# A change to a kernel

A Trainium2 kernel in Tile for eight cores. Each change is traced through the code before it is run; then its result is given, and at the end why.

## The inputs

From the reference program:

~~~python
kernel_name = 'mk_recurrent_d1_jaxref_r4_1e742a'
~~~

The reference program's inputs, by name, type and shape, before any split over the cores:

~~~text
L0_attn_hidden_states: bfloat16 [8, 512, 256]
L0_attn_Wq: bfloat16 [256, 256]
L0_attn_bq: bfloat16 [256]
L0_attn_Wk: bfloat16 [256, 256]
L0_attn_bk: bfloat16 [256]
L0_attn_Wv: bfloat16 [256, 256]
L0_attn_bv: bfloat16 [256]
L0_attn_dist_emb: bfloat16 [511, 16]
L0_attn_Wo: bfloat16 [256, 256]
L0_attn_bo: bfloat16 [256]
L0_attn_ln_gamma: bfloat16 [256]
L0_attn_ln_beta: bfloat16 [256]
L0_ffn_g1: bfloat16 [256]
L0_ffn_be1: bfloat16 [256]
L0_ffn_mix_w: bfloat16 [256, 256]
L0_ffn_mix_b: bfloat16 [256]
L0_ffn_g2: bfloat16 [256]
L0_ffn_be2: bfloat16 [256]
L0_ffn_router_w: bfloat16 [256, 8]
L0_ffn_w1: bfloat16 [8, 256, 1024]
L0_ffn_b1: bfloat16 [8, 1024]
L0_ffn_w2: bfloat16 [8, 1024, 256]
L0_ffn_b2: bfloat16 [8, 256]
~~~

## The kernel

This version passes the check below.

~~~python
import concourse.bass as bass
from concourse import mybir
BF = mybir.dt.bfloat16
F32 = mybir.dt.float32
ALU = mybir.AluOpType
ACT = mybir.ActivationFunctionType
PSUM = bass.MemoryType.PSUM
DRAM = bass.MemoryType.DRAM
S, E, H, D = 512, 256, 16, 16
NE, F = 8, 1024
TT = S // 128
NB, BS = 23, 64
NSLOT = 1536
I32 = mybir.dt.int32
PE = mybir.EngineType.PE
def input_shard_spec():
    return {"L0_attn_hidden_states": (("core_a", "core_b", "hbm"), None, None)}
def kernel(tc, ins, outs):
    nc = tc.nc
    out = outs[0]
    I = {k.replace("L0_attn_", "").replace("L0_ffn_", "f_"): v for k, v in ins.items()}
    ctx = []
    def pool(name, bufs=1, **kw):
        p = tc.tile_pool(name=name, bufs=bufs, **kw)
        v = p.__enter__()
        ctx.append(p)
        return v
    cst = pool("cst")
    wk = pool("wk", 2)
    att = pool("att")
    sm = pool("sm", 4)
    dr = pool("dr", space=DRAM)
    rt = pool("rt")
    up = pool("up", 2)
    qbp = pool("qbp", 2)
    tmp_cm = tc.tile_pool(name="tmp", bufs=1)
    tmp = tmp_cm.__enter__()
    x_sb = cst.tile([128, TT, E], BF, name="x_sb")
    for t in range(0, TT, 2):
        (nc.sync if t == 0 else nc.scalar).dma_start(out=x_sb[:, t:t + 2, :], in_=I["hidden_states"][0, 128 * t:128 * t + 256, :].rearrange("(t p) e -> p t e", p=128))
    ext = dr.tile([1040, 16], BF, name="ext")
    de = I["dist_emb"]
    nc.sync.dma_start(out=ext[256:767], in_=de[0:511])
    nc.sync.dma_start(out=ext[0:256], in_=de[255:511])
    nc.sync.dma_start(out=ext[767:1040], in_=de[510:511].to_broadcast([273, 16]))
    def load_w(nm, eng):
        t = cst.tile([128, 2, E], BF, name="w_" + nm)
        eng.dma_start(out=t[:], in_=I[nm].rearrange("(k p) e -> p k e", p=128))
        return t
    wkk = load_w("Wk", nc.scalar)
    wq = load_w("Wq", nc.scalar)
    b16, brow = {}, {}
    for nm in ("bk", "bq"):
        t = tmp.tile([16, 16], BF, name="b16" + nm)
        nc.sync.dma_start(out=t[:], in_=I[nm].rearrange("(h d) -> h d", d=16))
        b16[nm] = t
        t = tmp.tile([4, 2, 2, 32], BF, name="brow" + nm)
        for s in range(2):
            nc.sync.dma_start(out=t[:, s], in_=I[nm].rearrange("(u w c) -> w u c", u=2, c=32))
        brow[nm] = t
    L = tmp.tile([128, 8, 128], BF, name="L")
    v = ext[0:1024]
    nc.scalar.dma_start(out=L[:], in_=bass.AP(v.tensor, v.offset, [[16, 128], [2048, 8], [1, 128]]))
    wv = load_w("Wv", nc.sync)
    def load_bc(nm, eng):
        t = cst.tile([128, E], BF, name="bc_" + nm)
        eng.dma_start(out=t[:], in_=I[nm].rearrange("(o e) -> o e", o=1).to_broadcast([128, E]))
        return t
    bv = load_bc("bv", nc.sync)
    g1, be1 = [load_bc(n, nc.sync) for n in ("f_g1", "f_be1")]
    wmix = load_w("f_mix_w", nc.sync)
    mixb, g2, be2 = [load_bc(n, nc.sync) for n in ("f_mix_b", "f_g2", "f_be2")]
    rw = cst.tile([128, 2, NE], BF, name="rw")
    nc.sync.dma_start(out=rw[:], in_=I["f_router_w"].rearrange("(p k) e -> p k e", k=2))
    wo = load_w("Wo", nc.sync)
    bo, lng, lnb = [load_bc(n, nc.sync) for n in ("bo", "ln_gamma", "ln_beta")]
    b1n = cst.tile([NE, F], BF, name="b1n")
    nc.sync.dma_start(out=b1n[:], in_=I["f_b1"][:, :])
    b2n = cst.tile([NE, E], BF, name="b2n")
    nc.sync.dma_start(out=b2n[:], in_=I["f_b2"][:, :])
    w1 = cst.tile([128, NE, 2, F], BF, name="w1")
    w2 = cst.tile([128, NE, 8, E], BF, name="w2")
    for e in range(0, NE, 2):
        nc.sync.dma_start(out=w1[:, e:e + 2], in_=I["f_w1"][e:e + 2].rearrange("e (k p) f -> p e k f", p=128))
    for e in range(0, NE, 2):
        nc.sync.dma_start(out=w2[:, e:e + 2], in_=I["f_w2"][e:e + 2].rearrange("e (k p) d -> p e k d", p=128))
    ones = cst.tile([128, 128], BF, name="ones")
    nc.vector.memset(ones[:], 1.0)
    wz = {}
    for nm in ("bk", "bq"):
        z = tmp.tile([128, 2, H, 48], BF, name="wz" + nm)
        nc.vector.memset(z[:], 0.0)
        wz[nm] = z
    mhalf = cst.tile([128, 4], F32, name="mhalf")
    nc.vector.memset(mhalf[:], -0.5)
    ident = cst.tile([128, 128], BF, name="ident")
    nc.gpsimd.affine_select(out=ident[:], in_=ones[:], pattern=[[-1, 128]], compare_op=ALU.is_equal, fill=0.0, base=0, channel_multiplier=1)
    anti = tmp.tile([128, 128], BF, name="anti")
    nc.gpsimd.affine_select(out=anti[:], in_=ones[:], pattern=[[1, 128]], compare_op=ALU.is_equal, fill=0.0, base=-127, channel_multiplier=1)
    identf = cst.tile([128, 128], F32, name="identf")
    nc.vector.tensor_copy(identf[:], ident[:])
    onesx = tmp.tile([128, 8, 16], BF, name="onesx")
    nc.vector.memset(onesx[:], 1.0)
    def band(nm, step, base):
        m0 = tmp.tile([128, 8, 16], BF, name=nm + "0")
        nc.gpsimd.affine_select(out=m0[:], in_=onesx[:], pattern=[[step, 8], [0, 16]], compare_op=ALU.is_ge, fill=0.0, base=base, channel_multiplier=1)
        m1 = cst.tile([128, 8, 16], BF, name=nm)
        nc.gpsimd.affine_select(out=m1[:], in_=m0[:], pattern=[[-step, 8], [0, 16]], compare_op=ALU.is_ge, fill=0.0, base=15 - base, channel_multiplier=-1)
        return m1
    maskk = band("maskk", 16, -112)
    maskq = band("maskq", -16, 0)
    par = cst.tile([128, 2], F32, name="par")
    nc.vector.tensor_reduce(out=par[:], in_=maskq[:, :, 0].rearrange("p (a b) -> p b a", b=2), axis=mybir.AxisListType.X, op=ALU.add)
    psW = pool("psW", 2, space=PSUM)
    psS = pool("psS", 1, space=PSUM)
    psC = pool("psC", 1, space=PSUM)
    psM = pool("psM", 1, space=PSUM)
    def mbank():
        return psM.tile([128, 512], F32, name="psm")
    def wbank():
        return psW.tile([128, 512], F32, name="psw")
    def sbank(s):
        return psS.tile([128, 2, 64, 8], F32, name=f"sp{s}")
    def pow_mhalf(ap):
        nc.gpsimd.tensor_tensor(out=ap, in0=ap, in1=mhalf[:, 0:ap.shape[1]], op=ALU.pow)
    def stats(mv, src):
        st = sm.tile([128, 6], F32, name="st")
        nc.vector.bn_stats(out=st[:], in_=src)
        nc.vector.bn_aggr(out=mv, in_=st[:])
    def layernorm(dst, src, eps):
        mv = sm.tile([128, 2], F32, name="mv")
        stats(mv[:], src)
        rs = sm.tile([128, 1], F32, name="rs")
        nc.vector.tensor_scalar(out=rs[:], in0=mv[:, 1:2], scalar1=eps, scalar2=None, op0=ALU.add)
        pow_mhalf(rs[:])
        nc.vector.tensor_scalar(out=dst, in0=src, scalar1=mv[:, 0:1], scalar2=rs[:], op0=ALU.subtract, op1=ALU.mult)
    warm = mbank()
    for i in range(64):
        nc.tensor.matmul(warm[:, 0:128], lhsT=ones[:], rhs=ones[:], start=True, stop=True)
    acc = cst.tile([128, TT, E], F32, name="acc")
    sout = cst.tile([128, TT, E], F32, name="sout")
    xnb = tmp.tile([128, TT, E], BF, name="xnb")
    xnT = cst.tile([128, 2, S], BF, name="xnT")
    mv4 = cst.tile([128, TT, 2], F32, name="mv4")
    rs4 = cst.tile([128, TT], F32, name="rs4")
    for t in range(TT):
        stats(mv4[:, t, :], x_sb[:, t, :])
    nc.vector.tensor_scalar(out=rs4[:], in0=mv4[:, :, 1], scalar1=1e-5, scalar2=None, op0=ALU.add)
    pow_mhalf(rs4[:])
    for t in range(TT):
        nc.vector.tensor_scalar(out=xnb[:, t, :], in0=x_sb[:, t, :], scalar1=mv4[:, t, 0:1], scalar2=rs4[:, t:t + 1], op0=ALU.subtract, op1=ALU.mult)
    for k in range(2):
        ps = wbank()
        for t in range(TT):
            nc.tensor.matmul(ps[:, 128 * t:128 * t + 128], lhsT=xnb[:, t, 128 * k:128 * k + 128], rhs=ident[:], start=True, stop=True)
        nc.scalar.copy(xnT[:, k, :], ps[:])
    C, bias16, bcol = {}, {}, {}
    for nm, w in (("bk", wkk), ("bq", wq)):
        b16r = tmp.tile([16, 8, 16], BF, name="b16r" + nm)
        nc.vector.tensor_copy(b16r[:], b16[nm][:].unsqueeze(1).to_broadcast([16, 8, 16]))
        ps = mbank()
        nc.tensor.matmul(ps[:, 0:16], lhsT=b16r[:].rearrange("p i d -> p (i d)"), rhs=ident[0:16, 0:16], start=True, stop=True)
        nc.tensor.matmul(ps[:, 16:20], lhsT=brow[nm][:].rearrange("w s u c -> w (s u c)"), rhs=ident[0:4, 0:4], start=True, stop=True)
        t = tmp.tile([128, 20], F32, name="bias16" + nm)
        nc.vector.tensor_copy(t[:], ps[:, 0:20])
        bias16[nm] = t
    Qb, QB = {}, {}
    Kb = att.tile([128, 64, 8, 16], BF, name="Kb")
    for nm, w in (("bk", wkk), ("bq", wq)):
        for k in range(2):
            nc.vector.tensor_copy(wz[nm][:, k, :, 16:32], w[:, k].rearrange("p (h d) -> p h d", d=16))
    for nm in ("bk", "bq"):
        z = wz[nm]
        Cc = att.tile([128, 64, H], BF, name="C" + nm)
        for u in range(2):
            ps = sbank(u)
            pf = ps[:].rearrange("p u l h -> p (u l h)")
            for h in range(8):
                for k in range(2):
                    for j2 in range(2):
                        for g in range(4):
                            j = 2 * g + j2
                            if nm == "bk":
                                j = 7 - j
                            nc.tensor.matmul(pf[32 * g:32 * g + 32, 64 * h:64 * h + 64], lhsT=z[:, k, 8 * u + h, 16 - 16 * j2:48 - 16 * j2], rhs=xnT[:, k, j::8],
                                             start=(h == 0 and k == 0 and j2 == 0), stop=(h == 7 and k == 1 and j2 == 1), tile_position=(0, 32 * g))
            nc.vector.tensor_tensor(out=Cc[:, :, 8 * u:8 * u + 8], in0=pf[:, 0:512].rearrange("p (h a) -> p a h", a=64),
                                    in1=bias16[nm][:, 8 * u:8 * u + 8].unsqueeze(1).to_broadcast([128, 64, 8]), op=ALU.add)
        C[nm] = Cc
    def expand(nm, c, eng):
        Cc = C[nm]
        if nm == "bk":
            mask, dst = maskk, Kb[:, 16 * c:16 * c + 16]
        else:
            Qb[c] = qbp.tile([128, 16, 8, 16], BF, name="Qb")
            mask, dst = maskq, Qb[c][:]
        eng.tensor_tensor(out=dst,
                          in0=Cc[:, 16 * c:16 * c + 16].unsqueeze(2).to_broadcast([128, 16, 8, 16]),
                          in1=mask[:].unsqueeze(1).to_broadcast([128, 16, 8, 16]), op=ALU.mult)
    expand("bk", 0, nc.vector)
    expand("bq", 0, nc.vector)
    U = att.tile([128, 1024], BF, name="U")
    UR = att.tile([128, 1024], BF, name="UR")
    for T in range(0, 8, 2):
        ps = mbank()
        for q in range(2):
            nc.tensor.matmul(ps[:, 128 * q:128 * q + 128], lhsT=L[:, T + q, :], rhs=ident[:], start=True, stop=True)
            nc.tensor.matmul(ps[:, 384 - 128 * q:512 - 128 * q], lhsT=L[:, T + q, :], rhs=anti[:], start=True, stop=True)
        nc.scalar.copy(U[:, 128 * T:128 * T + 256], ps[:, 0:256])
        nc.scalar.copy(UR[:, 128 * (6 - T):128 * (6 - T) + 256], ps[:, 256:512])
    kT = att.tile([128, 4, S], BF, name="kT")
    pbias = cst.tile([128, 4, 2], F32, name="pbias")
    nc.vector.tensor_tensor(out=pbias[:], in0=bias16["bq"][:, 16:20].unsqueeze(2).to_broadcast([128, 4, 2]), in1=par[:].unsqueeze(1).to_broadcast([128, 4, 2]), op=ALU.mult)
    wp = {}
    for nm, w in (("bk", wkk), ("bq", wq)):
        p_ = cst.tile([128, 2, 4, 2, 2, 32], BF, name="wp" + nm)
        for k in range(2):
            for s in range(2):
                nc.gpsimd.tensor_copy(p_[:, k, :, s].rearrange("p w u c -> p u w c"), w[:, k].rearrange("p (u w c) -> p u w c", u=2, c=32))
        wp[nm] = p_
    for w in range(4):
        ps = wbank()
        for k in range(2):
            nc.tensor.matmul(ps[:], lhsT=wp["bk"][:, k, w].rearrange("p s u c -> p (s u c)"), rhs=xnT[:, k, :], start=(k == 0), stop=(k == 1))
        nc.scalar.activation(kT[:, w, :], ps[:], ACT.Identity, bias=bias16["bk"][:, 16 + w:17 + w], scale=1.0)
    def make_QB(a):
        QB[a] = qbp.tile([128, 4, 128, 2], BF, name="QB")
        ps = mbank()
        for w in range(4):
            for k in range(2):
                nc.tensor.matmul(ps[:, 128 * w:128 * w + 128], lhsT=wp["bq"][:, k, w].rearrange("p s u c -> p (s u c)"), rhs=xnT[:, k, 128 * a:128 * a + 128], start=(k == 0), stop=(k == 1))
        for e in range(2):
            nc.vector.scalar_tensor_tensor(out=QB[a][:, :, :, e], in0=ps[:].rearrange("p (w l) -> p w l", w=4), scalar=par[:, e:e + 1],
                                           in1=pbias[:, :, e:e + 1].to_broadcast([128, 4, 128]), op0=ALU.mult, op1=ALU.add)
    make_QB(0)
    V = att.tile([128, TT, H, 17], BF, name="V")
    nc.gpsimd.memset(V[:], 1.0)
    def make_v(t):
        ps = mbank()
        for k in range(2):
            nc.tensor.matmul(ps[:, 0:E], lhsT=xnT[:, k, 128 * t:128 * t + 128], rhs=wv[:, k, :], start=(k == 0), stop=(k == 1))
        nc.vector.tensor_tensor(out=V[:, t, :, 0:16], in0=ps[:, 0:E].rearrange("p (h d) -> p h d", d=16), in1=bv[:].rearrange("p (h d) -> p h d", d=16), op=ALU.add)
    for t in range(TT):
        nc.vector.tensor_scalar(out=acc[:, t, :], in0=x_sb[:, t, :], scalar1=mv4[:, t, 0:1], scalar2=rs4[:, t:t + 1], op0=ALU.subtract, op1=ALU.mult)
        nc.gpsimd.tensor_tensor(out=sout[:, t, :], in0=acc[:, t, :], in1=bo[:], op=ALU.add)
    n2b = cst.tile([128, TT, E], BF, name="n2b")
    comb = cst.tile([128, TT, NE], F32, name="comb")
    mka = cst.tile([128, TT, NE], F32, name="mka")
    rwf = cst.tile([128, 2, NE], F32, name="rwf")
    nc.gpsimd.tensor_copy(rwf[:], rw[:])
    rsn = cst.tile([128, TT], F32, name="rsn")
    nc.vector.tensor_tensor(out=rsn[:], in0=rs4[:], in1=rs4[:], op=ALU.mult)
    nc.vector.tensor_tensor(out=rsn[:], in0=rsn[:], in1=mv4[:, :, 1], op=ALU.mult)
    nc.vector.tensor_scalar(out=rsn[:], in0=rsn[:], scalar1=1e-5, scalar2=None, op0=ALU.add)
    pow_mhalf(rsn[:])
    def ffn_front(t):
        n1 = wk.tile([128, E], F32, name="n1")
        nc.vector.scalar_tensor_tensor(out=n1[:], in0=acc[:, t, :], scalar=rsn[:, t:t + 1], in1=g1[:], op0=ALU.mult, op1=ALU.mult)
        nc.vector.tensor_tensor(out=n1[:], in0=n1[:], in1=be1[:], op=ALU.add)
        n1b = wk.tile([128, E], BF, name="n1b")
        nc.vector.tensor_copy(n1b[:], n1[:])
        n1T = wk.tile([128, 2, 128], BF, name="n1T")
        ps = mbank()
        for k in range(2):
            nc.tensor.matmul(ps[:, 128 * k:128 * k + 128], lhsT=n1b[:, 128 * k:128 * k + 128], rhs=ident[:], start=True, stop=True)
        nc.vector.tensor_copy(n1T[:].rearrange("p k t -> p (k t)"), ps[:, 0:256])
        nc.gpsimd.tensor_tensor(out=n1[:], in0=n1[:], in1=acc[:, t, :], op=ALU.add)
        nc.gpsimd.tensor_tensor(out=n1[:], in0=n1[:], in1=mixb[:], op=ALU.add)
        ps = mbank()
        for k in range(2):
            nc.tensor.matmul(ps[:, 0:E], lhsT=n1T[:, k, :], rhs=wmix[:, k, :], start=(k == 0), stop=(k == 1))
        nc.vector.tensor_tensor(out=acc[:, t, :], in0=n1[:], in1=ps[:, 0:E], op=ALU.add)
        n2 = wk.tile([128, E], F32, name="n2")
        layernorm(n2[:], acc[:, t, :], 1e-5)
        nc.vector.tensor_tensor(out=n2[:], in0=n2[:], in1=g2[:], op=ALU.mult)
        nc.vector.tensor_tensor(out=n2[:], in0=n2[:], in1=be2[:], op=ALU.add)
        ps = mbank()
        for k in range(2):
            nc.tensor.matmul(ps[:, 128 * k:128 * k + 128], lhsT=n2[:, k::2], rhs=identf[:], start=True, stop=True)
        n2Tf = wk.tile([128, 2, 128], F32, name="n2Tf")
        nc.vector.tensor_copy(n2Tf[:].rearrange("p k t -> p (k t)"), ps[:, 0:256])
        nc.gpsimd.tensor_copy(n2b[:, t, :], n2[:])
        ps = mbank()
        for k in range(2):
            nc.tensor.matmul(ps[:, 0:NE], lhsT=n2Tf[:, k, :], rhs=rwf[:, k, :], start=(k == 0), stop=(k == 1))
        lg = sm.tile([128, NE], F32, name="lg")
        nc.vector.tensor_copy(lg[:], ps[:, 0:NE])
        m8 = sm.tile([128, 8], F32, name="m8")
        i8 = sm.tile([128, 8], mybir.dt.uint32, name="i8")
        nc.vector.max_with_indices(out_max=m8[:], out_indices=i8[:], in_=lg[:])
        i2 = sm.tile([128, 2], F32, name="i2")
        nc.vector.tensor_copy(i2[:], i8[:, 0:2])
        nm = sm.tile([128, 1], F32, name="nm")
        nc.vector.tensor_scalar(out=nm[:], in0=m8[:, 0:1], scalar1=-1.0, scalar2=None, op0=ALU.mult)
        ex = sm.tile([128, NE], F32, name="ex")
        sme = sm.tile([128, 1], F32, name="sme")
        nc.scalar.activation(ex[:], lg[:], ACT.Exp, bias=nm[:], scale=1.0, accum_out=sme[:])
        rse = sm.tile([128, 1], F32, name="rse")
        nc.vector.reciprocal(rse[:], sme[:])
        mk = sm.tile([128, NE], F32, name="mk")
        nc.vector.tensor_scalar(out=mk[:], in0=iota8[:], scalar1=i2[:, 0:1], scalar2=None, op0=ALU.is_equal)
        nc.vector.scalar_tensor_tensor(out=mka[:, t, :], in0=iota8[:], scalar=i2[:, 1:2], in1=mk[:], op0=ALU.is_equal, op1=ALU.add)
        nc.vector.scalar_tensor_tensor(out=comb[:, t, :], in0=ex[:], scalar=rse[:], in1=mka[:, t, :], op0=ALU.mult, op1=ALU.mult)
        cb = sm.tile([128, NE], BF, name="cb")
        nc.vector.tensor_copy(cb[:], comb[:, t, :])
        ps = mbank()
        nc.tensor.matmul(ps[0:NE, 0:128], lhsT=cb[:], rhs=ident[:], start=True, stop=True)
        cbT = sm.tile([NE, 128], BF, name="cbT")
        nc.vector.tensor_copy(cbT[:], ps[0:NE, 0:128])
        ps = mbank()
        nc.tensor.matmul(ps[:, 0:E], lhsT=cbT[:], rhs=b2n[:], start=True, stop=True)
        nc.vector.tensor_tensor(out=acc[:, t, :], in0=ps[:, 0:E], in1=acc[:, t, :], op=ALU.add)
    iot = cst.tile([128, 32], I32, name="iot")
    nc.gpsimd.iota(iot[:], pattern=[[1, 32]], base=0, channel_multiplier=0)
    iop = cst.tile([128, 1], I32, name="iop")
    nc.gpsimd.iota(iop[:], pattern=[[0, 1]], base=0, channel_multiplier=1)
    iotf = cst.tile([128, 32], F32, name="iotf")
    nc.gpsimd.tensor_copy(iotf[:], iot[:])
    iopf = cst.tile([128, 1], F32, name="iopf")
    nc.gpsimd.tensor_copy(iopf[:], iop[:])
    iota8 = iotf[:, 0:NE]
    iota64 = cst.tile([128, NE], F32, name="iota64")
    nc.gpsimd.tensor_scalar(out=iota64[:], in0=iota8, scalar1=float(BS), scalar2=None, op0=ALU.mult)
    tri = cst.tile([128, 128], BF, name="tri")
    nc.gpsimd.affine_select(out=tri[:], in_=ones[:], pattern=[[1, 128]], compare_op=ALU.is_ge, fill=0.0, base=-1, channel_multiplier=-1)
    ones8 = cst.tile([128, NE, NE], F32, name="ones8")
    nc.gpsimd.memset(ones8[:], 1.0)
    tri8 = cst.tile([128, NE, NE], F32, name="tri8")
    nc.gpsimd.affine_select(out=tri8[:], in_=ones8[:], pattern=[[1, NE], [-1, NE]], compare_op=ALU.is_ge, fill=0.0, base=0, channel_multiplier=0)
    zer = cst.tile([128, E], BF, name="zer")
    nc.gpsimd.memset(zer[:], 0.0)
    Xs = dr.tile([NSLOT, E], BF, name="Xs")
    nc.sync.dma_start(out=Xs[:, :].rearrange("(p c) e -> p c e", p=128), in_=zer[:].unsqueeze(1).to_broadcast([128, 12, E]))
    Ys = dr.tile([NSLOT, E], BF, name="Ys")
    idx = cst.tile([128, TT, 2], I32, name="idx")
    wgt = cst.tile([128, TT, 2], F32, name="wgt")
    ei = cst.tile([1, NB], I32, name="ei")
    b1g = cst.tile([128, 8, NB], F32, name="b1g")
    nT = cst.tile([128, 2, NSLOT], BF, name="nT")
    X = mybir.AxisListType.X
    def route():
        mb = rt.tile([128, TT, NE], BF, name="mb")
        nc.vector.tensor_copy(mb[:], mka[:])
        ps = mbank()
        first = True
        for t in range(TT):
            for u in range(t + 1):
                nc.tensor.matmul(ps[:, NE * t:NE * t + NE], lhsT=(tri if u == t else ones)[:], rhs=mb[:, u, :], start=first, stop=False)
                first = False
        for u in range(TT):
            nc.tensor.matmul(ps[:, 32:32 + NE], lhsT=ones[:], rhs=mb[:, u, :], start=False, stop=(u == TT - 1))
        pc = rt.tile([128, TT + 1, NE], F32, name="pc")
        nc.vector.tensor_copy(pc[:].rearrange("p t e -> p (t e)"), ps[:, 0:40])
        cmp = rt.tile([128, NE, NE], F32, name="cmp")
        nc.vector.tensor_tensor(out=cmp[:], in0=pc[:, TT, :].unsqueeze(2).to_broadcast([128, NE, NE]), in1=iota64[:].unsqueeze(1).to_broadcast([128, NE, NE]), op=ALU.is_gt)
        nb = rt.tile([128, NE], F32, name="nb")
        nc.vector.tensor_reduce(out=nb[:], in_=cmp[:], axis=X, op=ALU.add)
        nc.vector.tensor_tensor(out=cmp[:], in0=nb[:].unsqueeze(1).to_broadcast([128, NE, NE]), in1=tri8[:], op=ALU.mult)
        inc = rt.tile([128, NE], F32, name="inc")
        nc.vector.tensor_reduce(out=inc[:], in_=cmp[:], axis=X, op=ALU.add)
        exc = rt.tile([128, NE], F32, name="exc")
        nc.vector.tensor_tensor(out=exc[:], in0=inc[:], in1=nb[:], op=ALU.subtract)
        nc.vector.tensor_scalar(out=exc[:], in0=exc[:], scalar1=float(BS), scalar2=1.0, op0=ALU.mult, op1=ALU.add)
        val = rt.tile([128, TT, NE], F32, name="val")
        nc.vector.tensor_tensor(out=val[:], in0=pc[:, 0:TT, :], in1=exc[:].unsqueeze(1).to_broadcast([128, TT, NE]), op=ALU.add)
        nc.vector.tensor_tensor(out=val[:], in0=val[:], in1=mka[:], op=ALU.mult)
        v8 = rt.tile([128, TT, 8], F32, name="v8")
        for t in range(TT):
            nc.vector.max(out=v8[:, t, :], in_=val[:, t, :])
        nc.vector.tensor_scalar(out=idx[:], in0=v8[:, :, 0:2], scalar1=-1.0, scalar2=None, op0=ALU.add)
        prev = []
        for t in range(TT):
            for c in range(2):
                i = nc.gpsimd.indirect_dma_start(out=Xs[:, :], out_offset=bass.IndirectOffsetOnAxis(ap=idx[:, t, c:c + 1], axis=0), in_=n2b[:, t, :], in_offset=None)
                for p in prev:
                    tc.declare_no_dep(i.ins, p.ins, reason="unique rows")
                prev.append(i)
        cj = rt.tile([128, NB, NE], F32, name="cj")
        nc.vector.tensor_tensor(out=cj[:], in0=inc[:].unsqueeze(1).to_broadcast([128, NB, NE]), in1=iotf[:, 0:NB].unsqueeze(2).to_broadcast([128, NB, NE]), op=ALU.is_le)
        ej = rt.tile([128, NB], F32, name="ej")
        nc.vector.tensor_reduce(out=ej[:], in_=cj[:], axis=X, op=ALU.add)
        nc.vector.tensor_scalar(out=ej[:], in0=ej[:], scalar1=float(NE - 1), scalar2=None, op0=ALU.min)
        nc.vector.tensor_copy(ei[:], ej[0:1, :])
        oh = rt.tile([NE, NB], BF, name="oh")
        nc.vector.tensor_scalar(out=oh[:], in0=ej[0:NE, :], scalar1=iopf[0:NE, :], scalar2=None, op0=ALU.is_equal)
        ps = mbank()
        for ft in range(8):
            nc.tensor.matmul(ps[:, NB * ft:NB * ft + NB], lhsT=b1n[:, 128 * ft:128 * ft + 128], rhs=oh[:], start=True, stop=True)
        nc.vector.tensor_copy(b1g[:].rearrange("p f j -> p (f j)"), ps[:, 0:8 * NB])
        for c in range(2):
            nc.vector.tensor_tensor(out=cj[:, 0:TT], in0=val[:], in1=v8[:, :, c:c + 1].to_broadcast([128, TT, NE]), op=ALU.is_equal)
            nc.vector.scalar_tensor_tensor(out=cj[:, 0:TT], in0=cj[:, 0:TT], scalar=0.5, in1=comb[:], op0=ALU.mult, op1=ALU.mult)
            nc.vector.tensor_reduce(out=wgt[:, :, c], in_=cj[:, 0:TT], axis=X, op=ALU.add)
        for c in range(0, 12, 2):
            Xg = up.tile([128, 2, E], BF, name="Xg")
            nc.sync.dma_start(out=Xg[:], in_=Xs[128 * c:128 * c + 256, :].rearrange("(c p) e -> p c e", p=128))
            ps = mbank()
            for k in range(2):
                for q in range(2):
                    nc.tensor.matmul(ps[:, 256 * k + 128 * q:256 * k + 128 * q + 128], lhsT=Xg[:, q, 128 * k:128 * k + 128], rhs=ident[:], start=True, stop=True)
            nc.vector.tensor_copy(nT[:, :, 128 * c:128 * c + 256], ps[:].rearrange("p (k s) -> p k s", k=2))
    yTs = {}
    def moe_block(j):
        r = nc.values_load(ei[0:1, j:j + 1], engines=[PE], min_val=0, max_val=NE - 1)
        ps = mbank()
        w1f = w1[:].rearrange("p e k f -> p (e k f)")
        w2f = w2[:].rearrange("p e k d -> p (e k d)")
        for ft in range(8):
            for k in range(2):
                nc.tensor.matmul(ps[:, 64 * ft:64 * ft + 64], lhsT=w1f[:, bass.ds(r * 2048 + (1024 * k + 128 * ft), 128)], rhs=nT[:, k, BS * j:BS * j + BS], start=(k == 0), stop=(k == 1))
        u = up.tile([128, 8, BS], BF, name="u")
        nc.vector.tensor_tensor(out=u[:], in0=ps[:].rearrange("p (f s) -> p f s", f=8), in1=b1g[:, :, j:j + 1].to_broadcast([128, 8, BS]), op=ALU.add)
        th = up.tile([128, 8, BS], F32, name="th")
        nc.scalar.activation(th[:], u[:], ACT.Tanh, scale=0.5)
        hT = up.tile([128, 8, BS], BF, name="hT")
        nc.vector.scalar_tensor_tensor(out=hT[:], in0=th[:], scalar=1.0, in1=u[:], op0=ALU.add, op1=ALU.mult)
        py = wbank()
        for d in range(2):
            for ft in range(8):
                nc.tensor.matmul(py[:, 64 * d:64 * d + 64], lhsT=w2f[:, bass.ds(r * 2048 + (256 * ft + 128 * d), 128)], rhs=hT[:, ft, :], start=(ft == 0), stop=(ft == 7))
        if j % 2 == 0:
            yTs[0] = up.tile([128, 2, 2, BS], BF, name="yT")
        yT = yTs[0]
        nc.scalar.copy(yT[:, :, j % 2, :], py[:, 0:128].rearrange("p (d s) -> p d s", d=2))
        if j % 2 == 1 or j == NB - 1:
            n = 128 if j % 2 else 64
            pz = wbank()
            for d in range(2):
                nc.tensor.matmul(pz[0:n, 128 * d:128 * d + 128], lhsT=yT[:, d].rearrange("p b s -> p (b s)")[:, 0:n], rhs=ident[:], start=True, stop=True)
            ysb = up.tile([128, E], BF, name="ysb")
            nc.vector.tensor_copy(ysb[0:n, :], pz[0:n, 0:E])
            s0 = BS * (j - j % 2)
            nc.sync.dma_start(out=Ys[s0:s0 + n, :], in_=ysb[0:n, :])
    def moe_out():
        for t in range(TT):
            for c in range(2):
                yg = up.tile([128, E], BF, name="yg")
                nc.gpsimd.indirect_dma_start(out=yg[:], out_offset=None, in_=Ys[:, :], in_offset=bass.IndirectOffsetOnAxis(ap=idx[:, t, c:c + 1], axis=0))
                nc.vector.scalar_tensor_tensor(out=acc[:, t, :], in0=yg[:], scalar=wgt[:, t, c:c + 1], in1=acc[:, t, :], op0=ALU.mult, op1=ALU.add)
    tmp_cm.__exit__(None, None, None)
    rkp_cm = tc.tile_pool(name="rkp", bufs=3)
    rkp = rkp_cm.__enter__()
    pp_cm = tc.tile_pool(name="pp", bufs=2)
    pp = pp_cm.__enter__()
    units = [(a, b) for a in range(4) for b in range(4)]
    RKs, Ps, cpss = {}, {}, {}
    def w_bank(n, rq):
        if n >= len(units):
            return
        a, b = units[n]
        if rq == 0:
            RKs[n] = rkp.tile([128, H, 128], BF, name="RK")
        ps = wbank()
        for q in range(4):
            rb = 16 * b + rq * 4 + q
            j0 = 128 * a - 8 * rb + 504
            nc.tensor.matmul(ps[:, 128 * q:128 * q + 128], lhsT=U[:, j0:j0 + 128], rhs=Kb[:, rb].rearrange("p j h -> p (j h)"), start=True, stop=True)
        dst = RKs[n][:, :, 32 * rq:32 * rq + 32]
        src = ps[:].rearrange("p (r h) -> p h r", h=H)
        if rq == 3:
            nc.scalar.copy(dst, src)
        else:
            nc.vector.tensor_copy(dst, src)
    def qk(n, sp):
        a, b = units[n]
        for w in range(4):
            for g in range(4):
                s, u = divmod(g, 2)
                nc.tensor.matmul(sp[s][:, u, :, 2 * w:2 * w + 2], lhsT=kT[32 * g:32 * g + 32, w, 128 * b:128 * b + 128],
                                 rhs=QB[a][32 * g:32 * g + 32, w, 64 * s:64 * s + 64, :], start=(w == 0), stop=False, tile_position=(32 * g, 0))
    def rel_q(n, s, sp):
        a, b = units[n]
        for lb in range(8):
            l0 = 128 * a + 64 * s + 8 * lb
            m0 = 512 - l0 + 128 * b
            for u in range(2):
                nc.tensor.matmul(sp[s][:, u, 8 * lb:8 * lb + 8, :], lhsT=UR[:, m0:m0 + 128], rhs=Qb[a][:, 8 * s + lb, :, 8 * u:8 * u + 8], start=False, stop=False)
    def rel_k(n, s, sp):
        RK = RKs[n]
        for u in range(2):
            for h in range(8):
                nc.tensor.matmul(sp[s][:, u, :, h], lhsT=RK[:, 8 * u + h, :], rhs=ident[:, 64 * s:64 * s + 64], start=False, stop=(h == 7))
        if s == 0:
            Ps[n] = pp.tile([128, H, 128], BF, name="P")
        nc.scalar.activation(Ps[n][:, :, 64 * s:64 * s + 64].rearrange("p (u h) l -> p u h l", u=2), sp[s][:].rearrange("p u l h -> p u h l"), ACT.Exp, scale=0.25)
    def ctx_mm(n):
        a, b = units[n]
        if b == 0:
            cpss[a] = psC.tile([128, 512], F32, name="cps")
        for h in range(H):
            nc.tensor.matmul(cpss[a][:, 17 * h:17 * h + 17], lhsT=Ps[n][:, h, :], rhs=V[:, b, h, :], start=(b == 0 and h == 0), stop=(b == 3 and h == H - 1))
    def attn_out(a):
        c3 = cpss[a][:, 0:272].rearrange("p (h c) -> p h c", c=17)
        rc = sm.tile([128, H], F32, name="rc")
        nc.vector.reciprocal(rc[:], c3[:, :, 16])
        cn = wk.tile([128, H, 16], BF, name="cn")
        nc.vector.tensor_tensor(out=cn[:], in0=c3[:, :, 0:16], in1=rc[:].unsqueeze(2).to_broadcast([128, H, 16]), op=ALU.mult)
        attn_tail(a, cn)
    def attn_tail(a, cn):
        cf = cn[:].rearrange("p h d -> p (h d)")
        ps = mbank()
        for k in range(2):
            nc.tensor.matmul(ps[:, 128 * k:128 * k + 128], lhsT=cf[:, 128 * k:128 * k + 128], rhs=ident[:], start=True, stop=True)
        cT = wk.tile([128, 2, 128], BF, name="cT")
        nc.vector.tensor_copy(cT[:].rearrange("p k t -> p (k t)"), ps[:, 0:256])
        ps = mbank()
        for k in range(2):
            nc.tensor.matmul(ps[:, 0:E], lhsT=cT[:, k, :], rhs=wo[:, k, :], start=(k == 0), stop=(k == 1))
        so = sout[:, a, :]
        nc.vector.tensor_tensor(out=so, in0=so, in1=ps[:, 0:E], op=ALU.add)
        layernorm(so, so, 1e-12)
        nc.vector.tensor_tensor(out=so, in0=so, in1=lng[:], op=ALU.mult)
        nc.vector.tensor_tensor(out=so, in0=so, in1=lnb[:], op=ALU.add)
    for rq in range(4):
        w_bank(0, rq)
    expand("bk", 1, nc.vector)
    for rq in range(4):
        w_bank(1, rq)
    for n in range(len(units)):
        sp = [sbank(0), sbank(1)]
        qk(n, sp)
        if n < 2:
            expand("bk", n + 2, nc.vector)
        if n % 4 == 1 and n < 12:
            expand("bq", n // 4 + 1, nc.gpsimd)
            make_QB(n // 4 + 1)
        w_bank(n + 2, 0)
        rel_q(n, 0, sp)
        if n < 4:
            make_v(n)
        w_bank(n + 2, 1)
        rel_k(n, 0, sp)
        if n > 0:
            ctx_mm(n - 1)
            if n % 4 == 0:
                attn_out(n // 4 - 1)
        w_bank(n + 2, 2)
        rel_q(n, 1, sp)
        if 1 <= n < 5:
            ffn_front(n - 1)
        if n == 5:
            route()
        w_bank(n + 2, 3)
        rel_k(n, 1, sp)
    ctx_mm(len(units) - 1)
    attn_out(3)
    for j in range(NB):
        moe_block(j)
    moe_out()
    pp_cm.__exit__(None, None, None)
    rkp_cm.__exit__(None, None, None)
    fin = pool("fin")
    mine = fin.tile([128, TT, E], BF, name="mine")
    every = fin.tile([128, 8, TT * E], BF, name="every")
    for t in range(TT):
        g = wk.tile([128, E], F32, name="g")
        nc.scalar.activation(g[:], acc[:, t, :], ACT.Tanh, scale=0.5)
        nc.vector.scalar_tensor_tensor(out=g[:], in0=g[:], scalar=1.0, in1=acc[:, t, :], op0=ALU.add, op1=ALU.mult)
        nc.vector.scalar_tensor_tensor(out=g[:], in0=g[:], scalar=0.5, in1=sout[:, t, :], op0=ALU.mult, op1=ALU.mult)
        nc.vector.tensor_tensor(out=mine[:, t, :], in0=g[:], in1=x_sb[:, t, :], op=ALU.add)
    with tc.collective(replica_groups=[list(range(8))], shared_outs=[every[:]], sems=1) as cc:
        (recv,) = cc.sems
        cc.remote_dma_broadcast_einops(every[:], mine[:].rearrange("p t e -> p (t e)"), remote_sem=recv, repeat="R p f -> S p R f")
        cc.wait_inc(recv, 16, acquire=[every[:]])
    for t in range(TT):
        nc.sync.dma_start(out=out[:, 128 * t:128 * t + 128, :].rearrange("r p e -> p r e"), in_=every[:, :, E * t:E * t + E])
    for p in reversed(ctx):
        p.__exit__(None, None, None)
~~~

## The check

Each version is built for the chip and then run in the instruction-level simulator with its race detector on. The run must end, and the outputs must be finite and agree with the reference within bounds. A version can fail by a data race, a semaphore race, a deadlock, NaN or inf, wrong values, a read of memory that it has not written, or a refusal by the build. The simulator fills memory that was never written with NaN and refuses most reads of bytes that still belong to an earlier tile. Tile gives a tile its slot at its first write; tiles of one tag take their slots in the order in which the code first writes them, while other ready work may be reordered; a deadlock over slots is found when the kernel is built.

## Change 1, to the kernel above

~~~diff
--- before.py
+++ after.py
@@ -54,9 +54,8 @@
         t = tmp.tile([16, 16], BF, name="b16" + nm)
         nc.sync.dma_start(out=t[:], in_=I[nm].rearrange("(h d) -> h d", d=16))
         b16[nm] = t
-        t = tmp.tile([4, 2, 2, 32], BF, name="brow" + nm)
-        for s in range(2):
-            nc.sync.dma_start(out=t[:, s], in_=I[nm].rearrange("(u w c) -> w u c", u=2, c=32))
+        t = tmp.tile([2, 128], BF, name="brow" + nm)
+        nc.sync.dma_start(out=t[:], in_=I[nm].rearrange("(u c) -> u c", u=2))
         brow[nm] = t
     L = tmp.tile([128, 8, 128], BF, name="L")
     v = ext[0:1024]
@@ -109,8 +108,6 @@
         return m1
     maskk = band("maskk", 16, -112)
     maskq = band("maskq", -16, 0)
-    par = cst.tile([128, 2], F32, name="par")
-    nc.vector.tensor_reduce(out=par[:], in_=maskq[:, :, 0].rearrange("p (a b) -> p b a", b=2), axis=mybir.AxisListType.X, op=ALU.add)
     psW = pool("psW", 2, space=PSUM)
     psS = pool("psS", 1, space=PSUM)
     psC = pool("psC", 1, space=PSUM)
@@ -160,9 +157,9 @@
         nc.vector.tensor_copy(b16r[:], b16[nm][:].unsqueeze(1).to_broadcast([16, 8, 16]))
         ps = mbank()
         nc.tensor.matmul(ps[:, 0:16], lhsT=b16r[:].rearrange("p i d -> p (i d)"), rhs=ident[0:16, 0:16], start=True, stop=True)
-        nc.tensor.matmul(ps[:, 16:20], lhsT=brow[nm][:].rearrange("w s u c -> w (s u c)"), rhs=ident[0:4, 0:4], start=True, stop=True)
-        t = tmp.tile([128, 20], F32, name="bias16" + nm)
-        nc.vector.tensor_copy(t[:], ps[:, 0:20])
+        nc.tensor.matmul(ps[:, 16:18], lhsT=brow[nm][:], rhs=ident[0:2, 0:2], start=True, stop=True)
+        t = cst.tile([128, 18], F32, name="bias16" + nm)
+        nc.vector.tensor_copy(t[:], ps[:, 0:18])
         bias16[nm] = t
     Qb, QB = {}, {}
     Kb = att.tile([128, 64, 8, 16], BF, name="Kb")
@@ -208,30 +205,22 @@
             nc.tensor.matmul(ps[:, 384 - 128 * q:512 - 128 * q], lhsT=L[:, T + q, :], rhs=anti[:], start=True, stop=True)
         nc.scalar.copy(U[:, 128 * T:128 * T + 256], ps[:, 0:256])
         nc.scalar.copy(UR[:, 128 * (6 - T):128 * (6 - T) + 256], ps[:, 256:512])
-    kT = att.tile([128, 4, S], BF, name="kT")
-    pbias = cst.tile([128, 4, 2], F32, name="pbias")
-    nc.vector.tensor_tensor(out=pbias[:], in0=bias16["bq"][:, 16:20].unsqueeze(2).to_broadcast([128, 4, 2]), in1=par[:].unsqueeze(1).to_broadcast([128, 4, 2]), op=ALU.mult)
-    wp = {}
-    for nm, w in (("bk", wkk), ("bq", wq)):
-        p_ = cst.tile([128, 2, 4, 2, 2, 32], BF, name="wp" + nm)
-        for k in range(2):
-            for s in range(2):
-                nc.gpsimd.tensor_copy(p_[:, k, :, s].rearrange("p w u c -> p u w c"), w[:, k].rearrange("p (u w c) -> p u w c", u=2, c=32))
-        wp[nm] = p_
-    for w in range(4):
+    kT = att.tile([128, 2, S], BF, name="kT")
+    for u in range(2):
         ps = wbank()
         for k in range(2):
-            nc.tensor.matmul(ps[:], lhsT=wp["bk"][:, k, w].rearrange("p s u c -> p (s u c)"), rhs=xnT[:, k, :], start=(k == 0), stop=(k == 1))
-        nc.scalar.activation(kT[:, w, :], ps[:], ACT.Identity, bias=bias16["bk"][:, 16 + w:17 + w], scale=1.0)
+            nc.tensor.matmul(ps[:], lhsT=wkk[:, k, 128 * u:128 * u + 128], rhs=xnT[:, k, :], start=(k == 0), stop=(k == 1))
+        nc.scalar.activation(kT[:, u, :], ps[:], ACT.Identity, bias=bias16["bk"][:, 16 + u:17 + u], scale=1.0)
     def make_QB(a):
-        QB[a] = qbp.tile([128, 4, 128, 2], BF, name="QB")
-        ps = mbank()
-        for w in range(4):
+        QB[a] = qbp.tile([128, 2, 128, 8], BF, name="QB")
+        ps = mbank()
+        qs = wk.tile([128, 2, 128], BF, name="qs")
+        for u in range(2):
             for k in range(2):
-                nc.tensor.matmul(ps[:, 128 * w:128 * w + 128], lhsT=wp["bq"][:, k, w].rearrange("p s u c -> p (s u c)"), rhs=xnT[:, k, 128 * a:128 * a + 128], start=(k == 0), stop=(k == 1))
-        for e in range(2):
-            nc.vector.scalar_tensor_tensor(out=QB[a][:, :, :, e], in0=ps[:].rearrange("p (w l) -> p w l", w=4), scalar=par[:, e:e + 1],
-                                           in1=pbias[:, :, e:e + 1].to_broadcast([128, 4, 128]), op0=ALU.mult, op1=ALU.add)
+                nc.tensor.matmul(ps[:, 128 * u:128 * u + 128], lhsT=wq[:, k, 128 * u:128 * u + 128], rhs=xnT[:, k, 128 * a:128 * a + 128], start=(k == 0), stop=(k == 1))
+        nc.vector.tensor_tensor(out=qs[:], in0=ps[:, 0:256].rearrange("p (u l) -> p u l", u=2), in1=bias16["bq"][:, 16:18].unsqueeze(2).to_broadcast([128, 2, 128]), op=ALU.add)
+        for u in range(2):
+            nc.vector.tensor_tensor(out=QB[a][:, u], in0=qs[:, u].unsqueeze(2).to_broadcast([128, 128, 8]), in1=maskq[:, :, 0].unsqueeze(1).to_broadcast([128, 128, 8]), op=ALU.mult)
     make_QB(0)
     V = att.tile([128, TT, H, 17], BF, name="V")
     nc.gpsimd.memset(V[:], 1.0)
@@ -399,12 +388,13 @@
                 for q in range(2):
                     nc.tensor.matmul(ps[:, 256 * k + 128 * q:256 * k + 128 * q + 128], lhsT=Xg[:, q, 128 * k:128 * k + 128], rhs=ident[:], start=True, stop=True)
             nc.vector.tensor_copy(nT[:, :, 128 * c:128 * c + 256], ps[:].rearrange("p (k s) -> p k s", k=2))
-    yTs = {}
-    def moe_block(j):
+    yTs, regs, hTs = {}, {}, {}
+    w1f = w1[:].rearrange("p e k f -> p (e k f)")
+    w2f = w2[:].rearrange("p e k d -> p (e k d)")
+    def moe_a(j):
         r = nc.values_load(ei[0:1, j:j + 1], engines=[PE], min_val=0, max_val=NE - 1)
-        ps = mbank()
-        w1f = w1[:].rearrange("p e k f -> p (e k f)")
-        w2f = w2[:].rearrange("p e k d -> p (e k d)")
+        regs[j] = r
+        ps = mbank()
         for ft in range(8):
             for k in range(2):
                 nc.tensor.matmul(ps[:, 64 * ft:64 * ft + 64], lhsT=w1f[:, bass.ds(r * 2048 + (1024 * k + 128 * ft), 128)], rhs=nT[:, k, BS * j:BS * j + BS], start=(k == 0), stop=(k == 1))
@@ -412,25 +402,34 @@
         nc.vector.tensor_tensor(out=u[:], in0=ps[:].rearrange("p (f s) -> p f s", f=8), in1=b1g[:, :, j:j + 1].to_broadcast([128, 8, BS]), op=ALU.add)
         th = up.tile([128, 8, BS], F32, name="th")
         nc.scalar.activation(th[:], u[:], ACT.Tanh, scale=0.5)
-        hT = up.tile([128, 8, BS], BF, name="hT")
-        nc.vector.scalar_tensor_tensor(out=hT[:], in0=th[:], scalar=1.0, in1=u[:], op0=ALU.add, op1=ALU.mult)
+        hTs[j] = up.tile([128, 8, BS], BF, name="hT")
+        nc.vector.scalar_tensor_tensor(out=hTs[j][:], in0=th[:], scalar=1.0, in1=u[:], op0=ALU.add, op1=ALU.mult)
+    def moe_b(j):
+        r, hT = regs[j], hTs[j]
         py = wbank()
         for d in range(2):
             for ft in range(8):
                 nc.tensor.matmul(py[:, 64 * d:64 * d + 64], lhsT=w2f[:, bass.ds(r * 2048 + (256 * ft + 128 * d), 128)], rhs=hT[:, ft, :], start=(ft == 0), stop=(ft == 7))
         if j % 2 == 0:
             yTs[0] = up.tile([128, 2, 2, BS], BF, name="yT")
-        yT = yTs[0]
-        nc.scalar.copy(yT[:, :, j % 2, :], py[:, 0:128].rearrange("p (d s) -> p d s", d=2))
+        nc.scalar.copy(yTs[0][:, :, j % 2, :], py[:, 0:128].rearrange("p (d s) -> p d s", d=2))
         if j % 2 == 1 or j == NB - 1:
-            n = 128 if j % 2 else 64
-            pz = wbank()
-            for d in range(2):
-                nc.tensor.matmul(pz[0:n, 128 * d:128 * d + 128], lhsT=yT[:, d].rearrange("p b s -> p (b s)")[:, 0:n], rhs=ident[:], start=True, stop=True)
-            ysb = up.tile([128, E], BF, name="ysb")
-            nc.vector.tensor_copy(ysb[0:n, :], pz[0:n, 0:E])
-            s0 = BS * (j - j % 2)
-            nc.sync.dma_start(out=Ys[s0:s0 + n, :], in_=ysb[0:n, :])
+            moe_c(j - j % 2, 128 if j % 2 else 64, yTs[0])
+    def moe_c(j, n, yT):
+        pz = wbank()
+        for d in range(2):
+            nc.tensor.matmul(pz[0:n, 128 * d:128 * d + 128], lhsT=yT[:, d].rearrange("p b s -> p (b s)")[:, 0:n], rhs=ident[:], start=True, stop=True)
+        ysb = up.tile([128, E], BF, name="ysb")
+        nc.vector.tensor_copy(ysb[0:n, :], pz[0:n, 0:E])
+        nc.sync.dma_start(out=Ys[BS * j:BS * j + n, :], in_=ysb[0:n, :])
+    moe_steps = [lambda: moe_a(0)]
+    for j_ in range(NB):
+        if j_ + 1 < NB:
+            moe_steps.append(lambda j=j_ + 1: moe_a(j))
+        moe_steps.append(lambda j=j_: moe_b(j))
+    def moe(k):
+        for _ in range(min(k, len(moe_steps))):
+            moe_steps.pop(0)()
     def moe_out():
         for t in range(TT):
             for c in range(2):
@@ -461,13 +460,11 @@
             nc.scalar.copy(dst, src)
         else:
             nc.vector.tensor_copy(dst, src)
-    def qk(n, sp):
+    def qk(n, s, sp):
         a, b = units[n]
-        for w in range(4):
-            for g in range(4):
-                s, u = divmod(g, 2)
-                nc.tensor.matmul(sp[s][:, u, :, 2 * w:2 * w + 2], lhsT=kT[32 * g:32 * g + 32, w, 128 * b:128 * b + 128],
-                                 rhs=QB[a][32 * g:32 * g + 32, w, 64 * s:64 * s + 64, :], start=(w == 0), stop=False, tile_position=(32 * g, 0))
+        for u in range(2):
+            nc.tensor.matmul(sp[s][:, u].rearrange("p l h -> p (l h)"), lhsT=kT[:, u, 128 * b:128 * b + 128],
+                             rhs=QB[a][:, u, 64 * s:64 * s + 64, :].rearrange("p l h -> p (l h)"), start=True, stop=False)
     def rel_q(n, s, sp):
         a, b = units[n]
         for lb in range(8):
@@ -518,34 +515,32 @@
         w_bank(1, rq)
     for n in range(len(units)):
         sp = [sbank(0), sbank(1)]
-        qk(n, sp)
+        m = 3 if n >= 7 else 0
         if n < 2:
             expand("bk", n + 2, nc.vector)
+        for s in range(2):
+            qk(n, s, sp)
+            rel_q(n, s, sp)
+            w_bank(n + 2, 2 * s)
+            if n < 4 and s == 0:
+                make_v(n)
+            rel_k(n, s, sp)
+            moe(m)
+            w_bank(n + 2, 2 * s + 1)
+            if s == 0 and n > 0:
+                ctx_mm(n - 1)
+                if n % 4 == 0:
+                    attn_out(n // 4 - 1)
         if n % 4 == 1 and n < 12:
-            expand("bq", n // 4 + 1, nc.gpsimd)
+            expand("bq", n // 4 + 1, nc.vector)
             make_QB(n // 4 + 1)
-        w_bank(n + 2, 0)
-        rel_q(n, 0, sp)
         if n < 4:
-            make_v(n)
-        w_bank(n + 2, 1)
-        rel_k(n, 0, sp)
-        if n > 0:
-            ctx_mm(n - 1)
-            if n % 4 == 0:
-                attn_out(n // 4 - 1)
-        w_bank(n + 2, 2)
-        rel_q(n, 1, sp)
-        if 1 <= n < 5:
-            ffn_front(n - 1)
-        if n == 5:
+            ffn_front(n)
+        if n == 4:
             route()
-        w_bank(n + 2, 3)
-        rel_k(n, 1, sp)
+    moe(len(moe_steps))
     ctx_mm(len(units) - 1)
     attn_out(3)
-    for j in range(NB):
-        moe_block(j)
     moe_out()
     pp_cm.__exit__(None, None, None)
     rkp_cm.__exit__(None, None, None)
~~~

### Trace

**Step 1. Hunks in order.**
- `brow`: from [4,2,2,32] to [2,128], with one DMA per name.
- `par` is removed.
- The bias matmul writes `ps[:, 16:18]`. `bias16` becomes [128,18] and moves from `tmp` to `cst`.
- `kT` becomes [128,2,S] and `wp`, `pbias` are removed. `QB` becomes [128,2,128,8], and a new `qs` sits in `wk`.
- `moe_block` is split into `moe_a`, `moe_b`, `moe_c`, with dicts `regs`, `hTs` and a list `moe_steps`. PSUM tags `psm` and `psw` stay.
- `qk` takes `s`, uses full 128-row matmuls and drops `tile_position`.
- The main loop is reordered. `expand("bq")` goes to VectorE, `ffn_front(n)` and `route()` run earlier, and MoE steps are mixed into units 7 to 14.

**Step 2. Bias columns.** `I[nm].rearrange("(u c) -> u c", u=2)` puts b[128u+c] in row u. The matmul with `lhsT=brow[nm][:]`, `rhs=ident[0:2, 0:2]` has K=2, M=128, N=2, so output [p,u] = b[128u+p]. It has `start=True` in the same bank as columns 0:16. Per the Trainium skill's PSUM page, `first_mm` clears bits over the bank and not data, and columns 0:16 receive no further matmul. `nc.vector.tensor_copy(t[:], ps[:, 0:18])` reads only written columns. The old columns 18 and 19 have no remaining reader: `kT` uses 16+u and `make_QB` uses 16:18.

**Step 3. Lifetime of `bias16`.** Is it read after `tmp_cm.__exit__`? `make_QB(1..3)` runs in the main loop, after that exit, and reads `bias16["bq"]`. The line `t = cst.tile([128, 18], F32, name="bias16" + nm)` keeps those bytes, with a separate name for each of bk and bq. `maskq` is `m1`, also from `cst`, and `wq`, `wkk` are `cst` too.

**Step 4. `kT` and `QB` values.** For u, `lhsT=wkk[:, k, 128*u:128*u+128]` against `xnT[:, k, :]` gives channels 128u..128u+127 for 512 positions, one bank. Partition p is head 8u+p//16. `band("maskq", -16, 0)` keeps p-16j >= 0 and 15-p+16j >= 0, so `maskq[p,j,0]` is 1 exactly when p//16 = j. Then QB[p,u,l,h] = q[p]·[p//16 = h], and contracting 128 partitions leaves the 16 channels of head 8u+h. All terms of the other heads are finite times zero. q is rounded to bf16 once, and multiplying by 1 or 0 adds no error.

Shapes: `qs[:, u]` broadcasts to [128,128,8], and the mask [128,8] broadcasts over l. Both inputs lie in SBUF from partition 0. The `qs` add has one PSUM input and one SBUF input, within the one-PSUM-input limit.

**Step 5. `qk` banks.** `sp[s]` is [128,2,64,8] float32: u stride 512 × 4 = 2048 bytes, one bank. The output `sp[s][:, u]` flattened has 512 columns, and the rhs `QB[a][:, u, 64*s:64*s+64, :]` is 512 contiguous elements. Does `start=True` for u=1 destroy u=0? It clears another bank. Within a bank it is issued once, before `rel_q(n, s, sp)` and `rel_k(n, s, sp)`, which both use `start=False`. All 512 columns get their bits from `qk`, so the later matmuls add. The Trainium skill's PSUM page says matmuls start and complete in program order, and all share accumulators that Tile tracks. Dropping row tiles also removes the row-tile collision concern.

**Step 6. Unit order, n = 0.** `expand("bk", 2)` comes before `w_bank(2, 0)`, whose rb values 32..35 lie in Kb chunk 2. `w_bank` then gets rq = 0, 1, 2, 3 from `2 * s` and `2 * s + 1`, so `RKs[2]` is made at rq 0. rkp has 3 slots: RK 0, 1, 2. At n=1, RK 3 needs the slot of RK 0, whose last reader `rel_k(0, 1)` is earlier in the code.

At n=1, `rel_k(1,0)` makes P1 and `ctx_mm(0)` reads P0 and V[:,0] from `make_v(0)`. At n=2, P2 takes the P0 slot after that read. `ffn_front(0)` needs `acc`, `rsn`, `rwf`, `iota8`, all written before the loop.

**Step 7. Middle and last units.** At n=4, `ctx_mm(3)` uses V[:,3] made at n=3, then `attn_out(0)`. At n=5, `ctx_mm(4)` writes the single `cps` slot after `attn_out(0)` has read it. `expand("bq",1)` and `make_QB(1)` at n=1 precede the a=1 units from n=4. At n=5, Qb[2]/QB[2] replace index 0, last read at n=3; at n=9, index 3 replaces index 1, last read at n=7. `route()` at n=4 follows `ffn_front(3)` at n=3, so all of `mka`, `comb`, `n2b` exist. At n=15, `w_bank(17, ...)` returns, and `ctx_mm(15)` and `attn_out(3)` follow.

**Step 8. MoE step count.** There are 1 + 22 + 23 = 46 steps; n = 7..15 offers 9·2·3 = 54, and `min(k, len(moe_steps))` stops at empty. All run after `route()`, so `ei`, `b1g`, `nT` are written. Lambdas bind `j` by default argument. The order is a0, a1, b0, a2, b1, ..., a22, b21, b22.

**Step 9. MoE slots.** Could hT deadlock with two buffers? a0 and a1 fill both; b0 reads hT0 before a2 writes hT2. `u` and `th` end inside `moe_a`. yT is made in even b and read in the next b by `moe_c`; at j=22, `moe_c(22, 64, ...)` reads only columns 0:64 and writes Ys rows 1408..1471. py is released by the scalar copy before pz is read, and two `psw` slots serve them and `w_bank`. No tile in `psm` is held across a later `mbank()` write. Hence code order itself is a valid schedule for every tag.

**Step 10. Registers.** `regs[j]` now spans a(j), a(j+1), b(j), so two loaded indices overlap where one sufficed. The dict keeps 23 Python values. Whether this presses an allocator depends on unseen builder behaviour; by code order only two are live at once.

**Step 11. Space.** QB grows 2·2048 and qs 2·512; wp frees 2·2048 and kT 2048; bias16 adds under 200 bytes. The net falls. PSUM stays at 2+4+1+1 = 8 banks.

**Step 12. Weighing.** No fault was met. The riskiest new access is the read of `bias16["bq"]` by late `make_QB` calls, closed by its allocation in `cst`; the register overlap of step 10 is the leftover doubt. The forecast is that the version passes.

Verdict before the run: it passes the check (chance of passing: 88 in 100).

### Result

The version passed the check.

## Why change 1 passed

A near version read memory that it had not written, or went out of bounds:

~~~text
concourse.bass_interp.WorkerFailure: Worker process crashed during simulation: 1 (exit code 1), 2 (exit code 1), 3 (exit code 1), 4 (exit code 1), 5 (exit code 1), 6 (exit code 1), 7 (exit code 1), 8 (exit code 1)
Worker 1 raised RuntimeError: Attempt to read data for sbuf tensor Kb_332 (id: 57) accessed memory that's uninitialized
(The other workers' errors are in this exception's `raised`, and on stderr.)
~~~

From that version to this one:

~~~diff
--- before.py
+++ after.py
@@ -517,4 +517,6 @@
         sp = [sbank(0), sbank(1)]
         m = 3 if n >= 7 else 0
+        if n < 2:
+            expand("bk", n + 2, nc.vector)
         for s in range(2):
             qk(n, s, sp)
@@ -530,6 +532,4 @@
                 if n % 4 == 0:
                     attn_out(n // 4 - 1)
-        if n < 2:
-            expand("bk", n + 2, nc.vector)
         if n % 4 == 1 and n < 12:
             expand("bq", n // 4 + 1, nc.vector)
~~~

The rewritten unit loop could most easily have broken in `Kb`. `w_bank(n + 2, 2 * s)` reads `Kb[:, rb]` with `rb = 16 * b + rq * 4 + q`. At n = 0 the target is unit 2, so b = 2 and rq = 0 reads rows 32 to 35. Before the loop only `expand("bk", 0, nc.vector)` and `expand("bk", 1, nc.vector)` have run, which fill rows 0 to 31. Rows 32 to 47 come from `expand("bk", n + 2, nc.vector)` at n = 0, and rows 48 to 63 from the same call at n = 1.

In this version that call stands above `for s in range(2):`, so the write precedes all four `w_bank` calls for the unit in the code, and Tile tracks the read after the write.

The near version had the call below the `s` loop. The whole of `w_bank(2, 0..3)` then came first, with no earlier writer for Tile to order it behind. The run stopped with "sbuf tensor Kb_332" read as "uninitialized". The message names the tensor but not the reading instruction; the first one in code order is likely the `w_bank(2, 0)` matmul. The deciding rule, that a read of never-written memory fails, comes from the check and the message. Moving the call was the whole difference between the two versions.

On a chip. No chip run of this version is shown, and a pass in the simulator leaves that open.

The trace in hindsight. The forecast was right. The trace reached the deciding place in step 6: "`expand("bk", 2)` comes before `w_bank(2, 0)`, whose rb values 32..35 lie in Kb chunk 2". That is the order the near version broke.

The 46 MoE steps against 54 offered, the 8 PSUM banks and Ys rows 1408 to 1471 all recount as given.

Step 12 ranked the late `bias16["bq"]` read as riskiest; it is sound, but the near run shows the `Kb` order was the tighter spot.

Step 10 left register pressure to unseen builder behaviour. The pass settles that this build accepts it.

To carry over. When a loop that prefetches for unit n + 2 is reordered, compute the rows the first prefetch reads at n = 0 and check that the call filling those rows still stands earlier in the code.
